# Node-feature scaling and edge placement stage: part of the Scalar and Vector engines' work moved to GpSimd

A Trainium2 kernel in raw Bass, reviewed for correctness before it was run.

## The reference

~~~python
import numpy as np
import jax
import jax.numpy as jnp
def _softmax(x, axis=-1):
    return jax.nn.softmax(x, axis=axis)
def _gelu(x):
    return jax.nn.gelu(x, approximate=True)
def _silu(x):
    return jax.nn.silu(x)
def _sigmoid(x):
    return jax.nn.sigmoid(x)
def _layernorm(x, axis=-1, eps=1e-05):
    m = jnp.mean(x, axis=axis, keepdims=True)
    v = jnp.var(x, axis=axis, keepdims=True)
    return (x - m) / jnp.sqrt(v + eps)
def _scatter_add(tgt, idx, src, axis=0):
    return tgt.at[idx].add(src)
def _segment_sum(src, seg, n):
    return jax.ops.segment_sum(src, seg, n)
kernel_name = 'mk_gnn_resnorm_d2_gnn_r32_0ab05b'
def setup_inputs(seed: int=0):
    np.random.seed(seed)
    _w = jnp.asarray
    def _rec_inputs():
        import jax
        import jax.numpy as jnp
        _gk = jax.random.key(seed)
        x = -0.000202 + 1 * jax.random.normal(jax.random.fold_in(_gk, 1), (50000, 128), jnp.float32)
        src = jax.random.randint(jax.random.fold_in(_gk, 2), (50000,), 0, 50000, jnp.int32)
        dst = jnp.minimum((50000 * jax.random.uniform(jax.random.fold_in(_gk, 3), (50000,)) ** 2.0).astype(jnp.int32), 49999)
        _o = jnp.argsort(dst, stable=True)
        src = src[_o]
        dst = dst[_o]
        return (x, src, dst)
    x, src, dst = _rec_inputs()
    def _L0_gnn_setup():
        import jax, jax.numpy as jnp
        import numpy as np
        N_NODES = 50000
        N_EDGES = 18750
        D_IN = 128
        D_OUT = 128
        BN_EPS = 1e-05
        key = jax.random.key(seed)
        ks = jax.random.split(key, 6)
        X = jax.random.normal(ks[0], (N_NODES, D_IN), dtype=jnp.float32)
        W = jax.random.normal(ks[1], (D_IN, D_OUT), dtype=jnp.float32) * (1.0 / np.sqrt(D_IN))
        Wres = jax.random.normal(ks[2], (D_IN, D_OUT), dtype=jnp.float32) * (1.0 / np.sqrt(D_IN))
        gamma = jnp.ones((D_OUT,), dtype=jnp.float32)
        beta = jnp.zeros((D_OUT,), dtype=jnp.float32)
        src = jax.random.randint(ks[3], (N_EDGES,), 0, N_NODES, dtype=jnp.int32)
        dst = jax.random.randint(ks[4], (N_EDGES,), 0, N_NODES, dtype=jnp.int32)
        return {'X': X, 'W': W, 'Wres': Wres, 'gamma': gamma, 'beta': beta, 'src': src, 'dst': dst}
    _L0_gnn_all = _L0_gnn_setup()
    _L0_gnn_in = {k: v for k, v in _L0_gnn_all.items() if k in ('W', 'Wres', 'gamma', 'beta')}
    del _L0_gnn_all
    def _L1_gnn_setup():
        import jax, jax.numpy as jnp
        import numpy as np
        N = 50000
        E = 25000
        D = 128
        L = 2
        EPS = 1e-05
        def _layer_norm(y, g, b):
            mu = jnp.mean(y, axis=-1, keepdims=True)
            var = jnp.mean((y - mu) ** 2, axis=-1, keepdims=True)
            return (y - mu) * jax.lax.rsqrt(var + EPS) * g + b
        key = jax.random.key(seed)
        ks = jax.random.split(key, 16)
        x = jax.random.normal(ks[0], (N, D), dtype=jnp.float32)
        edge_index = jax.random.randint(ks[1], (2, E), 0, N, dtype=jnp.int64)
        s = 1.0 / np.sqrt(D)
        s2 = 1.0 / np.sqrt(2 * D)
        return {'x': x, 'edge_index': edge_index, 'W_enc': jax.random.normal(ks[2], (D, D), jnp.float32) * s, 'b_enc': jnp.zeros((D,), jnp.float32), 'msg_W1': jax.random.normal(ks[3], (L, D, 2 * D), jnp.float32) * s2, 'msg_b1': jnp.zeros((L, D), jnp.float32), 'msg_W2': jax.random.normal(ks[4], (L, D, D), jnp.float32) * s, 'msg_b2': jnp.zeros((L, D), jnp.float32), 'upd_W': jax.random.normal(ks[5], (L, D, 2 * D), jnp.float32) * s2, 'upd_b': jnp.zeros((L, D), jnp.float32), 'ln_g': jnp.ones((L, D), jnp.float32), 'ln_b': jnp.zeros((L, D), jnp.float32), 'W_out': jax.random.normal(ks[6], (D, D), jnp.float32) * s, 'b_out': jnp.zeros((D,), jnp.float32)}
    _L1_gnn_all = _L1_gnn_setup()
    _L1_gnn_in = {k: v for k, v in _L1_gnn_all.items() if k in ('W_enc', 'b_enc', 'msg_W1', 'msg_b1', 'msg_W2', 'msg_b2', 'upd_W', 'upd_b', 'ln_g', 'ln_b', 'W_out', 'b_out')}
    del _L1_gnn_all
    return {'x': x, 'src': src, 'dst': dst, 'L0_gnn_W': _L0_gnn_in['W'], 'L0_gnn_Wres': _L0_gnn_in['Wres'], 'L0_gnn_gamma': _L0_gnn_in['gamma'], 'L0_gnn_beta': _L0_gnn_in['beta'], 'L1_gnn_W_enc': _L1_gnn_in['W_enc'], 'L1_gnn_b_enc': _L1_gnn_in['b_enc'], 'L1_gnn_msg_W1': _L1_gnn_in['msg_W1'], 'L1_gnn_msg_b1': _L1_gnn_in['msg_b1'], 'L1_gnn_msg_W2': _L1_gnn_in['msg_W2'], 'L1_gnn_msg_b2': _L1_gnn_in['msg_b2'], 'L1_gnn_upd_W': _L1_gnn_in['upd_W'], 'L1_gnn_upd_b': _L1_gnn_in['upd_b'], 'L1_gnn_ln_g': _L1_gnn_in['ln_g'], 'L1_gnn_ln_b': _L1_gnn_in['ln_b'], 'L1_gnn_W_out': _L1_gnn_in['W_out'], 'L1_gnn_b_out': _L1_gnn_in['b_out']}
def reference(x, src, dst, L0_gnn_W, L0_gnn_Wres, L0_gnn_gamma, L0_gnn_beta, L1_gnn_W_enc, L1_gnn_b_enc, L1_gnn_msg_W1, L1_gnn_msg_b1, L1_gnn_msg_W2, L1_gnn_msg_b2, L1_gnn_upd_W, L1_gnn_upd_b, L1_gnn_ln_g, L1_gnn_ln_b, L1_gnn_W_out, L1_gnn_b_out):
    import jax
    import jax.numpy as jnp
    def _L0_gnn_ref(X, W, Wres, gamma, beta, src, dst):
        import jax, jax.numpy as jnp
        import numpy as np
        N_NODES = 50000
        N_EDGES = 18750
        D_IN = 128
        D_OUT = 128
        BN_EPS = 1e-05
        N = X.shape[0]
        ones_e = jnp.ones(src.shape[0], dtype=X.dtype)
        deg_out = jnp.clip(jax.ops.segment_sum(ones_e, src, num_segments=N), 1.0)
        deg_in = jnp.clip(jax.ops.segment_sum(ones_e, dst, num_segments=N), 1.0)
        norm_src = jax.lax.rsqrt(deg_out)[:, None]
        norm_dst = jax.lax.rsqrt(deg_in)[:, None]
        h = X * norm_src
        agg = jax.ops.segment_sum(h[src], dst, num_segments=N)
        agg = agg * norm_dst
        gX = jax.nn.relu(agg @ W)
        gX = gX + jax.nn.relu(X @ Wres)
        mean = jnp.mean(gX, axis=0)
        var = jnp.mean(jnp.square(gX - mean), axis=0)
        out = gamma * (gX - mean) * jax.lax.rsqrt(var + BN_EPS) + beta
        return out
    def _L1_gnn_ref(x, edge_index, W_enc, b_enc, msg_W1, msg_b1, msg_W2, msg_b2, upd_W, upd_b, ln_g, ln_b, W_out, b_out):
        import jax, jax.numpy as jnp
        import numpy as np
        N = 50000
        E = 25000
        D = 128
        L = 2
        EPS = 1e-05
        def _layer_norm(y, g, b):
            mu = jnp.mean(y, axis=-1, keepdims=True)
            var = jnp.mean((y - mu) ** 2, axis=-1, keepdims=True)
            return (y - mu) * jax.lax.rsqrt(var + EPS) * g + b
        h = x @ W_enc.T + b_enc
        row, col = (edge_index[0], edge_index[1])
        n_layers = msg_W1.shape[0]
        for l in range(n_layers):
            m = jnp.concatenate([h[row], h[col]], axis=-1)
            m = jax.nn.relu(m @ msg_W1[l].T + msg_b1[l])
            m = m @ msg_W2[l].T + msg_b2[l]
            agg = jax.ops.segment_sum(m, col, num_segments=h.shape[0])
            upd = jnp.concatenate([h, agg], axis=-1) @ upd_W[l].T + upd_b[l]
            h = _layer_norm(h + upd, ln_g[l], ln_b[l])
        return h @ W_out.T + b_out
    edge_index = jnp.stack([src, dst])
    x = _layernorm(x + _L0_gnn_ref(x, L0_gnn_W, L0_gnn_Wres, L0_gnn_gamma, L0_gnn_beta, src, dst), axis=-1)
    x = _layernorm(x + _L1_gnn_ref(x, edge_index, L1_gnn_W_enc, L1_gnn_b_enc, L1_gnn_msg_W1, L1_gnn_msg_b1, L1_gnn_msg_W2, L1_gnn_msg_b2, L1_gnn_upd_W, L1_gnn_upd_b, L1_gnn_ln_g, L1_gnn_ln_b, L1_gnn_W_out, L1_gnn_b_out), axis=-1)
    return x
_drawn_inputs = setup_inputs
def setup_inputs(seed=0):
    import zlib
    import numpy as np
    out = dict(_drawn_inputs(seed))
    spreads = {'L0_gnn_gamma': (1.0, 0.2),
     'L0_gnn_beta': (0.0, 0.1),
     'L1_gnn_b_enc': (0.0, 0.1),
     'L1_gnn_msg_b1': (0.0, 0.1),
     'L1_gnn_msg_b2': (0.0, 0.1),
     'L1_gnn_upd_b': (0.0, 0.1),
     'L1_gnn_ln_g': (1.0, 0.2),
     'L1_gnn_ln_b': (0.0, 0.1),
     'L1_gnn_b_out': (0.0, 0.1)}
    factors = {}
    for name, (base, spread) in spreads.items():
        noise = np.random.default_rng([zlib.crc32(name.encode()), seed]).standard_normal(out[name].shape)
        drawn = base * np.exp(spread * noise) if base else spread * noise
        out[name] = jnp.asarray(drawn.astype(out[name].dtype))
    for name, factor in factors.items():
        out[name] = (out[name] * factor).astype(out[name].dtype)
    return out
~~~

## The kernel before

This version passed the check below.

Parts that the change does not touch are left out, as marked.

~~~python
from contextlib import ExitStack
import concourse.bass as bass
from concourse import mybir
F32, F16, I32 = mybir.dt.float32, mybir.dt.float16, mybir.dt.int32
ALU, ACT, AX = mybir.AluOpType, mybir.ActivationFunctionType, mybir.AxisListType
P = 128
N, E, D, L = 50000, 50000, 128, 2
J = 4
CH = P * J
NC = -(-N // CH)
NPAD = NC * CH
LAST = (N - (NC - 1) * CH) // J
COLS = NC * J
TP = 392
EFULL = E // TP
EREST = E - EFULL * TP
ESPLIT = EFULL // 16 * 16
SG = 8
SNG = TP // SG
HI, HP, LO = 25, 32, 16
QT = TP // 4
NCHUNK = TP // J
S = 2 * TP
NB = S // 4
RE = 64
RC = 8
RG = 4
HR, QR, BEHIND = 3, 3, 2
XR = 4
HELD = 0
RING = 4
DB, DR = 4, 3
SHARE = 4
PRE = 48
W = P + J
EW = -(-NCHUNK // 3)
EPS = 1e-5
class Mem:
    def semaphore(self, nc, name):
        self.sems.append(nc.alloc_semaphore(self.tag + name))
# ... lines 41 to 58 left out
def is_last(c):
    return isinstance(c, int) and c == NC - 1
def parts(c):
    return LAST if is_last(c) else P
def slot_uses(ring, b):
    return len(range(b, NC, ring))
def finish_degrees(nc, m, dve, k, ps_hist, s_root):
    nc.vector.tensor_scalar(m.norm[:, k, :], ps_hist[:, 0:COLS], 1.0, None, ALU.max).then_inc(s_root, 1)
    dve.wait_ge(s_root, 2)
    nc.vector.reciprocal(m.norm[:, k, :], m.norm[:, k, :])
def rank_stage(nc, m, a):
    with ExitStack() as ctx:
        sem = lambda n: m.semaphore(nc, n)
        sb = lambda n, s, d=F32: ctx.enter_context(nc.sbuf_tensor(m.tag + n, s, d))
        pb = lambda n, k: ctx.enter_context(nc.psum_tensor(m.tag + n, [P, k, 512], F32))
# ... lines 74 to 98 left out
        with nc.Block() as block:
# ... lines 100 to 110 left out
            @block.gpsimd
            def _(pool):
                nc.gpsimd.iota(iota_f[:], pattern=[[1, COLS]], base=0, channel_multiplier=0,
                               allow_small_or_imprecise_dtypes=True).then_inc(s_iota, 1)
                nc.gpsimd.iota(m.lane[:], pattern=[[0, 1]], base=0, channel_multiplier=1,
                               allow_small_or_imprecise_dtypes=True).then_inc(s_iota, 1)
                nc.gpsimd.iota(iota_i[:], pattern=[[1, P]], base=0, channel_multiplier=0).then_inc(s_iota, 1)
                nc.gpsimd.iota(lane_i[:], pattern=[[0, 1]], base=0, channel_multiplier=1).then_inc(s_iota, 1)
                nc.gpsimd.memset(ones[:], 1.0).then_inc(s_const, 1)
                pool.wait_ge(s_const, 1)
                nc.gpsimd.affine_select(out=m.ident[:], in_=ones[:], compare_op=ALU.is_equal, fill=0.0, base=0,
                                        pattern=[[1, P]], channel_multiplier=-1).then_inc(s_const, 1)
# ... lines 123 to 125 left out
            def _(dve):
                links = [0]
                def link(ins):
                    links[0] += 1
                    ins.then_inc(s_chain, 1)
                    dve.wait_ge(s_chain, links[0])
                nc.vector.memset(edge[:], -1).then_inc(s_pad, 1)
                nc.vector.memset(m.eps[:], EPS)
# ... lines 134 to 195 left out
                nc.vector.tensor_tensor(wide[0:HI, :, :], cnt[0:HI, :].unsqueeze(1).to_broadcast([HI, HI, LO]),
                                        m.ident[0:HI, 0:HI].unsqueeze(2).to_broadcast([HI, HI, LO]), ALU.mult).then_inc(s_wide, 1)
                link(nc.vector.tensor_tensor_scan(out=run[:], data0=cnt[:], data1=m.zero_h[:, 0:1].to_broadcast([P, LO]), initial=over[:],
                                                  op0=ALU.add, op1=ALU.add))
# ... lines 200 to 214 left out
                def pick(b):
# ... lines 216 to 218 left out
                    nc.vector.tensor_tensor(picked[:, b % 2, :, :], ps_r[:, b % 2, 0:P].rearrange("p (u l) -> p u l", l=LO),
                                            hot_lo[:, b * SG:b * SG + SG, :], ALU.mult).then_inc(s_pick, 1)
                    dve.wait_ge(s_pick, b + 1)
                    nc.vector.tensor_reduce(m.pos[:, b * SG:b * SG + SG], picked[:, b % 2, :, :], AX.X, ALU.add).then_inc(s_pos, 1)
                def source_hots(b):
                    if b >= 2:
# ... lines 225 to 231 left out
                for b in range(SNG + 2):
                    if b < SNG:
                        source_hots(b)
                    if b >= 2:
                        pick(b - 2)
                dve.wait_ge(s_counted, SNG)
                finish_degrees(nc, m, dve, 0, ps_big[:, 3, :], s_root)
                dve.wait_ge(s_pos, SNG)
                link(nc.vector.tensor_copy(it(0), m.pos[:]))
                nc.vector.tensor_scalar(it(1), it(0), 127, None, ALU.bitwise_and)
# ... lines 242 to 245 left out
            def _(act):
# ... lines 247 to 266 left out
                act.wait_ge(s_root, 1)
                nc.scalar.activation(m.norm[:, 0, :], m.norm[:, 0, :], ACT.Sqrt).then_inc(s_root, 1)
            @block.tensor
            def _(pe):
# ... lines 271 to 285 left out
                def flip(b):
                    if b >= 2:
                        pe.wait_ge(s_turned, b - 1)
                    for k in range(2):
                        t = b * SG + 4 * k
                        last = nc.tensor.matmul(ps_t[:, b % 2, k * P:(k + 1) * P],
                                                hot_hi[:, t:t + 4, :].rearrange("p u h -> p (u h)"), m.ident_h[:], start=True, stop=True)
                    last.then_inc(s_turn, 1)
                def equal(b):
                    pe.wait_ge(s_turned, b + 1)
                    for k in range(2):
                        q = 2 * b + k
                        if q >= 3:
                            pe.wait_ge(s_same, q - 2)
                        for u in range(4):
                            part, to = hi_t[:, b % 3, u, k, :], ps_big[:, q % 3, u * P:(u + 1) * P]
                            nc.tensor.matmul(to, m.ident_h[:], neg_h[:], start=True, stop=False)
                            last = nc.tensor.matmul(to, part, part, start=False, stop=True)
                        last.then_inc(s_eq, 1)
                def rank(b):
                    pe.wait_ge(s_same, 2 * b + 2)
                    if b >= 2:
                        pe.wait_ge(s_pick, b - 1)
                    for k in range(2):
                        for u in range(4):
                            t = b * SG + 4 * k + u
                            to = ps_r[:, b % 2, (4 * k + u) * LO:(4 * k + u + 1) * LO]
                            nc.tensor.matmul(to, same[:, b % 2, 4 * k + u, :], hot_lo[:, t, :], start=True, stop=False)
                            for d in range(2):
                                last = nc.tensor.matmul(to, hi_t[:, b % 3, u, k, :], base_h[:, d, :, t // 4], start=False, stop=d == 1)
                    last.then_inc(s_rank, 1)
                def count(b):
                    pe.wait_ge(s_hot, b + 1)
                    for u in range(SG):
                        last = nc.tensor.matmul(ps_big[:, 3, 0:COLS], low[:, b % 2, u, :], high[:, b % 2, u, :], start=b == 0 and u == 0,
                                                stop=b == SNG - 1 and u == SG - 1)
                    last.then_inc(s_counted, 1)
                for b in range(SNG + 2):
                    if b < SNG:
                        flip(b)
                    if 1 <= b <= SNG:
                        equal(b - 1)
                    if b >= 2:
                        rank(b - 2)
                    if 1 <= b <= SNG:
                        count(b - 1)
def place_stage(nc, m, x):
    R = 4
    with ExitStack() as ctx:
        sem = lambda n: m.semaphore(nc, n)
        sb = lambda n, s, d=F32: ctx.enter_context(nc.sbuf_tensor(m.tag + n, s, d))
        pb = lambda n: ctx.enter_context(nc.psum_tensor(m.tag + n, [P, 512], F32))
        ints = sb("ints", [P, 7, TP], I32)
        hot_p, hot_q = sb("hot_p", [P, 2, SG, P], F16), sb("hot_q", [P, 2, SG, COLS], F16)
        val1, val2 = sb("val1", [P, 2, SG, P], F16), sb("val2", [P, 2, SG, P], F16)
        xin, h = sb("xin", [P, R, CH]), sb("h", [P, R, CH])
        ps_v1, ps_v2 = pb("ps_v1"), pb("ps_v2")
        s_chain, s_h = sem("s_chain"), sem("s_h")
        s_x, s_out = [sem(f"s_x{r}") for r in range(R)], [sem(f"s_out{r}") for r in range(R)]
        s_hot_p, s_hot_q, s_val, s_put, s_got = sem("s_hot_p"), sem("s_hot_q"), sem("s_val"), sem("s_put"), sem("s_got")
        with nc.Block() as block:
            @block.sync
            def _(sp):
                def load(c):
                    if c >= R:
                        sp.wait_ge(s_h, c - R + 1)
                    sp.dma_start(xin[0:parts(c), c % R, :], chunk_rows(x, c)).then_inc(s_x[c % R], 16)
                for c in range(R):
                    load(c)
                for c in range(NC):
                    sp.wait_ge(s_h, c + 1)
                    sp.dma_start(chunk(m.table_h, c), h[:, c % R, :]).then_inc(s_out[c % R], 16)
                    if c + R - 1 < NC and c >= 1:
                        load(c + R - 1)
                for b in range(R):
                    sp.wait_ge(s_out[b], 16 * slot_uses(R, b))
            @block.vector
            def _(dve):
                links = [0]
                def link(ins):
                    links[0] += 1
                    ins.then_inc(s_chain, 1)
                    dve.wait_ge(s_chain, links[0])
                def scale(c):
                    dve.wait_ge(s_x[c % R], 16 * (c // R + 1))
                    if c >= R:
                        dve.wait_ge(s_out[c % R], 16 * (c // R))
                    k = parts(c)
                    rows = lambda t: t[0:k, c % R, :].rearrange("p (j d) -> p j d", j=J)
                    nc.vector.tensor_tensor(rows(h), rows(xin), m.norm[0:k, 0, c * J:(c + 1) * J].unsqueeze(2).to_broadcast([k, J, D]),
                                            ALU.mult).then_inc(s_h, 1)
                for g in range(SNG):
                    if g >= 2:
                        dve.wait_ge(s_val, g - 1)
                    nc.vector.tensor_tensor(hot_p[:, g % 2, :, :], m.iota[:, 0:P].unsqueeze(1).to_broadcast([P, SG, P]),
                                            m.pos_low[:, g * SG:g * SG + SG].unsqueeze(2).to_broadcast([P, SG, P]), ALU.is_equal).then_inc(s_hot_p, 1)
                    scale(2 * g)
                    if g >= 2:
                        dve.wait_ge(s_put, g - 1)
                    for u in range(SG):
                        t = g * SG + u
                        last = nc.vector.tensor_scalar(hot_q[:, g % 2, u, :], m.iota[:], m.pos_high[:, t:t + 1], None, ALU.is_equal)
                    last.then_inc(s_hot_q, 1)
                    scale(2 * g + 1)
                dve.wait_ge(s_got, 1)
                it = lambda k: ints[:, k, :]
                nc.vector.tensor_copy(it(0), ps_v1[:, 0:TP])
                link(nc.vector.tensor_copy(it(1), ps_v2[:, 0:TP]))
                nc.vector.tensor_scalar(it(2), it(0), 5, None, ALU.arith_shift_left)
                link(nc.vector.tensor_scalar(it(4), it(1), 2048, None, ALU.add))
                nc.vector.tensor_scalar(it(5), it(4), 7, None, ALU.arith_shift_right)
                link(nc.vector.tensor_scalar(it(6), it(4), 127, None, ALU.bitwise_and))
                nc.vector.tensor_tensor(m.esrc[:], it(2), it(5), ALU.add)
                nc.vector.tensor_copy(m.elocal[:], it(6))
            @block.gpsimd
            def _(pool):
                nc.gpsimd.memset(m.ring[:].rearrange("p (r w) -> p r w", w=W)[:, :, D:W], 1.0)
            @block.scalar
            def _(act):
                for g in range(SNG):
                    act.wait_ge(s_hot_p, g + 1)
                    if g >= 2:
                        act.wait_ge(s_put, g - 1)
                    for u in range(SG):
                        t = g * SG + u
                        nc.scalar.activation(val1[:, g % 2, u, :], hot_p[:, g % 2, u, :], ACT.Copy, scale=m.v1[:, t:t + 1])
                        last = nc.scalar.activation(val2[:, g % 2, u, :], hot_p[:, g % 2, u, :], ACT.Copy, scale=m.v2[:, t:t + 1])
                    last.then_inc(s_val, 1)
            @block.tensor
            def _(pe):
                for g in range(SNG):
                    pe.wait_ge(s_hot_q, g + 1)
                    pe.wait_ge(s_val, g + 1)
                    for u in range(SG):
                        first, end = g == 0 and u == 0, g == SNG - 1 and u == SG - 1
                        nc.tensor.matmul(ps_v1[:, 0:COLS], val1[:, g % 2, u, :], hot_q[:, g % 2, u, :], start=first, stop=end)
                        last = nc.tensor.matmul(ps_v2[:, 0:COLS], val2[:, g % 2, u, :], hot_q[:, g % 2, u, :], start=first, stop=end)
                    last.then_inc(s_put, 1)
                pe.wait_ge(s_put, SNG)
                pe.sem_inc(s_got, 1)
B2, LG, LB, GAMMA, BETA, BENC = 0, 2, 4, 6, 7, 8
def weight_loads(m, a):
    col = lambda k: m.cols[:, k:k + 1]
    column = lambda v: v.rearrange("(d o) -> d o", o=1)
    row = lambda v: v.rearrange("(o d) -> o d", o=1).to_broadcast([P, D])
    loads = [(m.w0[:], a["L0_gnn_W"]), (m.wres[:], a["L0_gnn_Wres"]), (m.nat[:, 8, :], a["L1_gnn_W_out"]),
             (m.wenc[:], a["L1_gnn_W_enc"])]
    for l in range(L):
        loads += [(m.nat[:, 4 * l:4 * l + 2, :], a["L1_gnn_msg_W1"][l].rearrange("o (k i) -> o k i", k=2)),
                  (m.nat[:, 4 * l + 2:4 * l + 4, :], a["L1_gnn_upd_W"][l].rearrange("o (k i) -> o k i", k=2)),
                  (m.w2[:, l, :], a["L1_gnn_msg_W2"][l]), (col(B2 + l), column(a["L1_gnn_msg_b2"][l])),
                  (col(LG + l), column(a["L1_gnn_ln_g"][l])), (col(LB + l), column(a["L1_gnn_ln_b"][l])),
                  (m.rows[:, 2 * l, :], row(a["L1_gnn_msg_b1"][l])), (m.rows[:, 2 * l + 1, :], row(a["L1_gnn_upd_b"][l]))]
    loads += [(col(GAMMA), column(a["L0_gnn_gamma"])), (col(BETA), column(a["L0_gnn_beta"])),
              (col(BENC), column(a["L1_gnn_b_enc"])), (m.rows[:, 4, :], row(a["L1_gnn_b_out"]))]
    return loads
def plan_stage(nc, m):
    K = TP // 4
    with ExitStack() as ctx:
        sem = lambda n: m.semaphore(nc, n)
        sb = lambda n, s, d=F32: ctx.enter_context(nc.sbuf_tensor(m.tag + n, s, d))
        pb = lambda n, k: ctx.enter_context(nc.psum_tensor(m.tag + n, [P, k, 512], F32))
        step = sb("step", [P, S])
        ones = sb("ones", [P, P])
        ones_h = sb("ones_h", [P, P], F16)
        row_n = sb("row_n", [P, 1 + TP])
        sen_row = sb("sen_row", [P, 1 + TP])
        int_row = sb("int_row", [P, 2, TP], I32)
        cols = sb("cols", [K, 4, 4])
        bound = sb("bound", [K, NCHUNK])
        cnt_w = sb("cnt_w", [K, 4, P])
        ended, ended1, at_e = sb("ended", [K, 4, S]), sb("ended1", [K, 4, S]), sb("at_e", [K, 4, S], F16)
        full = sb("full", [K, 4, NCHUNK])
        local_t = sb("local_t", [K, 4, P], F16)
        e_num = sb("e_num", [K, 4])
        n_s, n_c, e_s, lo, hi, loc, ge, past, within = (sb(n, [P, S]) for n in ("n_s", "n_c", "e_s", "lo", "hi", "loc", "ge", "past", "within"))
        ti = sb("ti", [1, 9, S], I32)
        tf, ends = sb("tf", [1, 3, NCHUNK]), sb("ends", [1, 4, 3 * EW], I32)
        ps_c = pb("ps_c", 4)
        ps_s = [pb("ps_s0", 2), pb("ps_s1", 2)]
        wt, spread = sb("wt", [P, 9, P]), sb("spread", [P, 5, P])
        flat, mean = sb("flat", [S // 7, 7, P], F16), sb("mean", [P, 6, L])
        s_drel, s_flat, s_flat_t, s_d = sem("s_drel"), sem("s_flat"), sem("s_flat_t"), sem("s_d")
        ps_w = [ps_c[:, 3, :], ps_s[0][:, 0, :], ps_s[0][:, 1, :], ps_s[1][:, 0, :], ps_s[1][:, 1, :]]
        s_spread, s_t, s_c, s_m, s_k, s_row = sem("s_spread"), sem("s_t"), sem("s_c"), sem("s_m"), sem("s_k"), sem("s_row")
        s_iota, s_chain, s_cols, s_x, s_n, s_lo, s_hi, s_at, s_loc, s_full, s_rows = (
            sem(n) for n in ("s_iota", "s_chain", "s_cols", "s_x", "s_n", "s_lo", "s_hi", "s_at", "s_loc", "s_full", "s_rows"))
        halves = lambda t: t.rearrange("p (h s) -> p h s", h=2)
        with nc.Block() as block:
            @block.gpsimd
            def _(pool):
                nc.gpsimd.iota(step[:], pattern=[[1, S]], base=0, channel_multiplier=0,
                               allow_small_or_imprecise_dtypes=True).then_inc(s_iota, 1)
                nc.gpsimd.iota(row_n[:], pattern=[[1, 1 + TP]], base=-1, channel_multiplier=0,
                               allow_small_or_imprecise_dtypes=True).then_inc(s_iota, 1)
                nc.gpsimd.iota(e_num[:], pattern=[[K, 4]], base=0, channel_multiplier=1,
                               allow_small_or_imprecise_dtypes=True).then_inc(s_iota, 1)
                nc.gpsimd.iota(bound[:], pattern=[[4 * P, NCHUNK]], base=4 * P, channel_multiplier=0,
                               allow_small_or_imprecise_dtypes=True).then_inc(s_iota, 1)
                nc.gpsimd.memset(ones[:], 1.0).then_inc(s_iota, 1)
                nc.gpsimd.memset(ones_h[:], 1.0).then_inc(s_iota, 1)
                for e in range(PRE):
                    nc.gpsimd.indirect_dma_start(
                        out=m.ring[:, e * W:e * W + P], out_offset=None, in_=m.table_h[:, :],
                        in_offset=bass.IndirectOffsetOnAxis(ap=m.esrc[:, e:e + 1], axis=0)).then_inc(s_row, 16)
                pool.wait_ge(s_row, 16 * PRE)
            @block.vector
            def _(dve):
                links = [0]
                col = lambda k: m.cols[:, k:k + 1]
                def link(ins):
                    links[0] += 1
                    ins.then_inc(s_chain, 1)
                    dve.wait_ge(s_chain, links[0])
                def weights():
                    for k, c in enumerate((BENC, LB, LB + 1, B2, B2 + 1)):
# ... lines 502 to 615 left out
            def _(pe):
# ... lines 617 to 639 left out
                last.then_inc(s_cols, 1)
                pe.wait_ge(s_x, 1)
                part = lambda h: slice(h * (S // 2), h * (S // 2) + S // 2)
                def reduce(to, lhs, what):
# ... lines 644 to 656 left out
                R = S // 7
# ... lines 658 to 662 left out
            def _(act):
                R = S // 7
# ... lines 665 to 670 left out
def edge_stage(nc, m, table, table_q, agg, degrees, x=None):
    F = P + 1 if degrees else P
    AW = W if degrees else P
    AR = 3 if degrees else QR
    where = (lambda j: (j // 2) * 512 + (j % 2) * W) if degrees else (lambda j: j * P)
    with ExitStack() as ctx:
        sem = lambda n: m.semaphore(nc, n)
        sb = lambda n, s, d=F32: ctx.enter_context(nc.sbuf_tensor(m.tag + n, s, d))
        pb = lambda n, k, b=2: ctx.enter_context(nc.psum_tensor(m.tag + n, [P, b, k], F32))
# ... lines 680 to 702 left out
        with nc.Block() as block:
            @block.sync
            def _(sp):
# ... lines 706 to 712 left out
                def landed(c):
                    sp.wait_ge(s_out[c % 2], (32 if degrees else 16) * (c // 2 + 1))
                    if not degrees and c + RC < NCHUNK:
                        sp.wait_ge(s_q[c % 2], 16 * (c // 2 + 1) + (16 * (RC - 1) if c % 2 == 0 else 0))
                    sp.sem_inc(s_n, 1)
                for c in range(NCHUNK):
                    if c % 24 == 0:
                        ends = load(mybir.EngineType.SP, m.chunk_end[0:1, c // 3:c // 3 + 8])
                    at, to = c % RC, turn_back(c)
                    sp.wait_ge(s_chain, third(ends, c) if c < NCHUNK - 1 else S)
                    if degrees:
                        sp.dma_start(agg[to * P:(to + 1) * P, :], acc[:, at * J * W:(at + 1) * J * W]).then_inc(s_out[c % 2], 16)
                        sp.dma_start(m.deg[:, 1, to * J:(to + 1) * J], acc[:, at * J * W:(at + 1) * J * W].rearrange("p (j w) -> p j w", w=W)[:, :, D],
                                     allow_slow_non_contiguous=True).then_inc(s_out[c % 2], 16)
                    else:
                        sp.dma_start(agg[to * P:(to + 1) * P, :], acc[:, at * CH:(at + 1) * CH]).then_inc(s_out[c % 2], 16)
                        if c + RC < NCHUNK:
                            sp.dma_start(q_ring[:, at * CH:(at + 1) * CH], chunk(table_q, turn_back(c + RC))).then_inc(s_q[c % 2], 16)
# ... lines 731 to 733 left out
            @block.gpsimd
            def _(pool):
                if degrees:
                    pool.sem_inc(s_prow, first)
                def landed(g):
                    pool.wait_ge(s_row[g % RG], 64 * (g // RG + 1 - first // RG))
                    pool.sem_inc(s_prow, 1)
                for g in range(first, NCHUNK):
                    if g >= RE // 4:
                        k = g - RE // 4
                        if k % 24 == 0:
                            ends = load(mybir.EngineType.Pool, m.tile_end[0:1, k // 3:k // 3 + 8])
                        pool.wait_ge(s_seg if degrees else s_pq, third(ends, k))
                        pool.sem_inc(s_go, 1)
                    for j in range(4):
# ... lines 749 to 757 left out
            def _(dve):
# ... lines 759 to 761 left out
                def hot(i):
                    if i >= HR:
                        dve.wait_ge(s_seg, i - HR + 1)
                    nc.vector.tensor_tensor(onehot[:, i % HR, :, :], m.iota[:, 0:P].unsqueeze(1).to_broadcast([P, 4, P]),
                                            m.drel[:, 4 * i:4 * i + 4].unsqueeze(2).to_broadcast([P, 4, P]), ALU.is_equal).then_inc(s_hot_v, 1)
                def chain(i):
                    if i % 8 == 0:
# ... lines 769 to 773 left out
                    for j in range(4):
                        s = 4 * i + j
                        to = place[j]
                        if s >= 1:
                            dve.wait_ge(s_chain, s)
                        nc.vector.scalar_tensor_tensor(out=to, in0=to, scalar=m.keep[:, s:s + 1], in1=ps_a[:, i % AR, where(j):where(j) + F],
                                                       op0=ALU.mult, op1=ALU.add).then_inc(s_chain, 1)
                def relu_x(c):
                    dve.wait_ge(s_res, c + 1)
# ... lines 783 to 794 left out
                if degrees:
                    dve.wait_ge(s_n, RC + NCHUNK)
                    nc.vector.tensor_scalar(m.norm[:, 1, :], m.deg[:, 1, :], 1.0, None, ALU.max).then_inc(s_root, 1)
                    dve.wait_ge(s_root, 2)
                    nc.vector.reciprocal(m.norm[:, 1, :], m.norm[:, 1, :])
            @block.scalar
            def _(act):
                if degrees:
                    def load_x(c):
                        if c >= XR:
                            act.wait_ge(s_flip_x, c - XR + 1)
                        act.dma_start(xin[0:parts(c), c % XR, :], chunk_rows(x, c)).then_inc(s_x[c % XR], 16)
                    def copy_x(c):
                        act.wait_ge(s_flip_x, c + 1)
# ... lines 809 to 814 left out
                    def hot_a(i):
# ... lines 816 to 819 left out
                        act.wait_ge(s_gap, 4 * (i - i // SHARE) + 4)
                        nc.scalar.activation(onehot[:, i % HR, :, :], onehot[:, i % HR, :, :], ACT.Relu, bias=m.one[:], scale=-1.0).then_inc(s_hot, 1)
                    for c in range(XR):
                        load_x(c)
# ... lines 824 to 836 left out
                    act.wait_ge(s_root, 1)
                    nc.scalar.activation(m.norm[:, 1, :], m.norm[:, 1, :], ACT.Sqrt).then_inc(s_root, 1)
                else:
                    def load_drel(g):
                        if g >= DR:
                            act.wait_ge(s_turned, 2 * DB * (g - DR + 1))
                        act.dma_start(d_ring[:, g % DR, :], m.table_d[0:1, g * DB * CH:(g + 1) * DB * CH].to_broadcast([P, DB * CH])).then_inc(s_d[g % DR], 16)
                    def turn(i):
                        g = i // DB
# ... lines 846 to 853 left out
                        act.wait_ge(s_turned, 2 * i + 1)
                        nc.scalar.activation(to, to, ACT.Relu, bias=m.one[:], scale=-1.0).then_inc(s_turned, 1)
                    for g in range(DR - 1):
                        load_drel(g)
# ... lines 858 to 867 left out
            def _(pe):
# ... lines 869 to 893 left out
                def segment(i):
                    pe.wait_ge(s_hot_v, i + 1)
                    pe.wait_ge(s_msg, i + 1)
                    if i >= QR:
                        pe.wait_ge(s_chain, 4 * (i - QR + 1))
                    for j in range(4):
                        last = nc.tensor.matmul(ps_a[:, i % QR, j * P:(j + 1) * P], msg[:, i % QR, j * P:(j + 1) * P], onehot[:, i % HR, j, :], start=True, stop=True)
                    last.then_inc(s_seg, 1)
                def sum_rows(i):
# ... lines 903 to 908 left out
                    if i >= AR:
                        pe.wait_ge(s_chain, 4 * (i - AR + 1))
                    pe.wait_ge(s_prow, landed[0])
                    pe.wait_ge(s_n, landed[1])
# ... lines 913 to 915 left out
                def flip_x(c):
                    pe.wait_ge(s_x[c % XR], 16 * (c // XR + 1))
                    if c >= 1:
                        pe.wait_ge(s_x_t, c)
# ... lines 920 to 964 left out
def conv_stage(nc, m):
    with ExitStack() as ctx:
        sem = lambda n: m.semaphore(nc, n)
        sb = lambda n, ring=2: ctx.enter_context(nc.sbuf_tensor(m.tag + n, [P, ring, CH], F32))
        pb = lambda n: ctx.enter_context(nc.psum_tensor(m.tag + n, [P, 2, CH], F32))
        r_in, g_t = (sb(n, RING) for n in ("r_in", "g_t"))
        sum_a = ctx.enter_context(nc.sbuf_tensor(m.tag + "sum_a", [P, RING, J * W], F32))
# ... lines 972 to 976 left out
        with nc.Block() as block:
# ... lines 978 to 998 left out
            @block.gpsimd
            def _(pool):
                wide = lambda b: sum_a[:, b, :].rearrange("p (j w) -> p j w", w=W)
                def scale(c, b, turn):
                    pool.wait_ge(s_sa[b], turn * 16 + 16)
                    if reused(c, RING):
                        pool.wait_ge(s_flip_a, c - (RING - 1))
                    nc.gpsimd.tensor_tensor(rows(agg[:, b, :]), wide(b)[:, :, 0:D],
                                            m.norm[:, 1, bass.ds(c * J, J)].unsqueeze(2).to_broadcast([P, J, D]), ALU.mult).then_inc(s_agg, 1)
                pipelined(pool, [(scale, 0)])
            @block.vector
# ... lines 1010 to 1052 left out
def node_stage(nc, m, x, out, layer):
    conv, final = layer < 0, layer == L - 1
    nxt = layer + 1
    with ExitStack() as ctx:
        sem = lambda n: m.semaphore(nc, n)
        sems = lambda n: [sem(f"{n}{b}") for b in range(RING)]
        sb = lambda n, ring=RING: ctx.enter_context(nc.sbuf_tensor(m.tag + n, [P, ring, CH], F32))
        small = lambda n, k: ctx.enter_context(nc.sbuf_tensor(m.tag + n, [P, 2, J, k], F32))
        one = lambda n, k: ctx.enter_context(nc.sbuf_tensor(m.tag + n, [P, k], F32))
        pbank = lambda n, k: ctx.enter_context(nc.psum_tensor(m.tag + n, [P, k, CH], F32))
# ... lines 1063 to 1083 left out
        with nc.Block() as block:
            @block.sync
            def _(sp):
                if conv:
                    sp.wait_ge(s_pad, 1)
                def load(c, b, turn):
# ... lines 1090 to 1093 left out
                    if conv:
                        if reused(c, RING):
                            sp.wait_ge(s_y, c - (RING - 1))
                        sp.dma_start(in_x[0:parts(c), b, :], chunk_rows(x, c)).then_inc(s_x[b], 16)
                    else:
                        sp.dma_start(in_z[:, b, :], m.table_z[layer][bass.ds(c * P, P), :]).then_inc(s_z[b], 16)
                def load_x1(c, b, turn):
                    if reused(c, RING):
                        sp.wait_ge(s_proj, c - (RING - 1))
                    sp.dma_start(in_x[:, b, :], m.table_z[0][bass.ds(c * P, P), :]).then_inc(s_x[b], 16)
                def store(c, b, turn):
                    if final:
                        sp.wait_ge(s_res, c * J + J)
                        sp.dma_start(chunk_rows(out, c), res[0:parts(c), b, :]).then_inc(s_store["r"][b], 16)
                        return
                    sp.wait_ge(s_z_t, c + 1)
# ... lines 1110 to 1116 left out
            @block.gpsimd
            def _(pool):
                def add_bias(c, b, turn):
                    pool.wait_ge(s_x[b], turn * 16 + 16)
                    nc.gpsimd.tensor_tensor(rows(in_x[:, b, :]), rows(in_x[:, b, :]), over_j(bias[:]), ALU.add).then_inc(s_added, 1)
                def make_extra(c, b, turn):
                    if reused(c, RING):
                        pool.wait_ge(s_y, c - (RING - 1))
                    nc.gpsimd.tensor_tensor(rows(extra[:, b, :]), over_j(m.ub2[:, layer, :]),
                                            m.deg[:, 1, bass.ds(c * J, J)].unsqueeze(2).to_broadcast([P, J, D]), ALU.mult).then_inc(s_extra_m, 1)
                    pool.wait_ge(s_extra_m, c + 1)
                    nc.gpsimd.tensor_tensor(rows(extra[:, b, :]), rows(extra[:, b, :]), over_j(m.bu[:, layer, :]), ALU.add).then_inc(s_extra, 1)
                if conv:
                    pool.wait_ge(s_bias, 2)
                    pipelined(pool, [(add_bias, 0)])
                else:
                    pipelined(pool, [(make_extra, 0)])
            @block.scalar
            def _(act):
# ... lines 1136 to 1145 left out
                def norm_y(c, b, turn):
# ... lines 1147 to 1149 left out
                    for j in range(J):
                        src, dst = y[:, b, j * D:(j + 1) * D], z[:, b, j * D:(j + 1) * D]
                        if conv:
                            nc.scalar.activation(dst, src, ACT.Identity, scale=rstd[:, b % 2, j, :], bias=shift[:, b % 2, j, :]).then_inc(s_norm, 1)
                        else:
                            nc.scalar.activation(dst, src, ACT.Copy, scale=rstd[:, b % 2, j, :]).then_inc(s_norm, 1)
                def norm_v(c, b, turn):
                    act.wait_ge(s_rstd2, c + 1)
                    if reused(c, RING):
                        act.wait_ge(s_store["r"][b], turn * 16)
                    for j in range(J):
                        nc.scalar.activation(res[:, b, j * D:(j + 1) * D], v[:, b, j * D:(j + 1) * D], ACT.Copy,
                                             scale=rstd2[:, b % 2, j, :]).then_inc(s_res, 1)
                def copy_z(c, b, turn):
                    act.wait_ge(s_flip_z, c + 1)
# ... lines 1165 to 1186 left out
            def _(pe):
# ... lines 1188 to 1218 left out
                def project(c, b, turn):
                    pe.wait_ge(s_z_t, c + 1)
                    if final:
                        pe.wait_ge(s_x[b], turn * 16 + 16)
                    if reused(c, 2):
                        pe.wait_ge(s_v if final else s_out_q, c - 1)
# ... lines 1225 to 1241 left out
            def _(dve):
# ... lines 1243 to 1266 left out
                def make_v(c, b, turn):
                    dve.wait_ge(s_proj, c + 1)
                    if reused(c, RING):
                        dve.wait_ge(s_res, c * J - J * (RING - 1))
                    nc.vector.tensor_tensor(rows(v[:, b, :]), rows(ps_q[:, b % 2, :]), over_j(m.bout[:]), ALU.add).then_inc(s_v, 1)
                def statistics(src, st, ready, s_stat, c, b):
                    dve.wait_ge(ready, c + 1)
# ... lines 1274 to 1283 left out
                def offset_y(c, b, turn):
# ... lines 1285 to 1287 left out
                    nc.vector.scalar_tensor_tensor(out=shift[:, b % 2, :, :], in0=mv[:, b % 2, :, 0:1], scalar=-1.0, in1=rstd[:, b % 2, :, :],
                                                   op0=ALU.mult, op1=ALU.mult).then_inc(s_shift, 1)
                stats_y = lambda c, b, turn: statistics(y, st, s_y, s_stat, c, b)
                moments_y = lambda c, b, turn: moments(st, mv, s_stat, s_aggr, c, b)
# ... lines 1292 to 1295 left out
                def evacuate_p(c, b, turn):
                    dve.wait_ge(s_proj, c + 1)
                    if reused(c, RING):
                        dve.wait_ge(s_store["p"][b], turn * 16)
                    nc.vector.tensor_tensor(rows(p_out[:, b, :]), rows(ps_p[:, b % 2, :]), over_j(m.bp[:, nxt, :]), ALU.add).then_inc(s_out_p, 1)
                if final:
                    pipelined(dve, [(invert_y, 3), (invert_v, 8), (make_y, 1), (make_v, 6), (stats_y, 1), (stats_v, 6), (moments_y, 1), (moments_v, 6)])
# ... lines 1303 to 1306 left out
def build(nc, a, out):
    m = Mem()
    table = lambda n, r, w: nc.dram_tensor(n, [r, w], F32, kind="Internal").ap()
# ... lines 1310 to 1313 left out
    m.table_d = nc.dram_tensor("table_d", [1, S * P], F16, kind="Internal").ap()
    m.table_s, m.table_t = table("table_s", NC * P, J * W), table("table_t", NC * P, CH)
    with ExitStack() as ctx:
        sb = lambda n, s, d=F32: ctx.enter_context(nc.sbuf_tensor(n, s, d))
# ... lines 1318 to 1344 left out
        with nc.sbuf_tensor("held", [P, slot_uses(RING, HELD) * CH], F32) as m.held:
# ... lines 1346 to 1351 left out
def kernel(**inputs):
# ... lines 1353 to 1357 left out
    for name, value in inputs.items():
        value = np.ascontiguousarray(value)
        arrays[f"in_{name}"] = value
        a[name] = nc.dram_tensor(f"in_{name}", value.shape, mybir.dt.from_np(value.dtype), kind="ExternalInput").ap()
    out = nc.dram_tensor("out_0", (N, D), F32, kind="ExternalOutput").ap()
# ... lines 1363 to 1365 left out
~~~

## The change

The placement stage has a busy Vector engine and a busy Scalar engine while GpSimd is nearly idle after one memset. The change gives GpSimd the odd chunks of the `x * norm` scaling, and in three groups of every seven it also builds `val2` as one broadcast multiply in place of eight activations. `s_h` becomes one semaphore per chunk parity, so that each has a single incrementing engine. A new `s_val2` tells TensorE when the GpSimd groups are ready, and tells the Vector engine when `hot_p` may be overwritten.

~~~diff
--- before.py
+++ after.py
@@ -330,8 +330,10 @@
                     if 1 <= b <= SNG:
                         count(b - 1)
 def place_stage(nc, m, x):
     R = 4
+    by_pool = lambda g: g % 7 in (1, 3, 5)
+    pool_groups = lambda g: sum(by_pool(k) for k in range(g + 1))
     with ExitStack() as ctx:
         sem = lambda n: m.semaphore(nc, n)
         sb = lambda n, s, d=F32: ctx.enter_context(nc.sbuf_tensor(m.tag + n, s, d))
         pb = lambda n: ctx.enter_context(nc.psum_tensor(m.tag + n, [P, 512], F32))
@@ -339,22 +341,23 @@
         hot_p, hot_q = sb("hot_p", [P, 2, SG, P], F16), sb("hot_q", [P, 2, SG, COLS], F16)
         val1, val2 = sb("val1", [P, 2, SG, P], F16), sb("val2", [P, 2, SG, P], F16)
         xin, h = sb("xin", [P, R, CH]), sb("h", [P, R, CH])
         ps_v1, ps_v2 = pb("ps_v1"), pb("ps_v2")
-        s_chain, s_h = sem("s_chain"), sem("s_h")
+        s_chain, s_h = sem("s_chain"), [sem("s_h0"), sem("s_h1")]
         s_x, s_out = [sem(f"s_x{r}") for r in range(R)], [sem(f"s_out{r}") for r in range(R)]
         s_hot_p, s_hot_q, s_val, s_put, s_got = sem("s_hot_p"), sem("s_hot_q"), sem("s_val"), sem("s_put"), sem("s_got")
+        s_val2 = sem("s_val2")
         with nc.Block() as block:
             @block.sync
             def _(sp):
                 def load(c):
                     if c >= R:
-                        sp.wait_ge(s_h, c - R + 1)
+                        sp.wait_ge(s_h[c % 2], (c - R) // 2 + 1)
                     sp.dma_start(xin[0:parts(c), c % R, :], chunk_rows(x, c)).then_inc(s_x[c % R], 16)
                 for c in range(R):
                     load(c)
                 for c in range(NC):
-                    sp.wait_ge(s_h, c + 1)
+                    sp.wait_ge(s_h[c % 2], c // 2 + 1)
                     sp.dma_start(chunk(m.table_h, c), h[:, c % R, :]).then_inc(s_out[c % R], 16)
                     if c + R - 1 < NC and c >= 1:
                         load(c + R - 1)
                 for b in range(R):
@@ -372,12 +375,14 @@
                         dve.wait_ge(s_out[c % R], 16 * (c // R))
                     k = parts(c)
                     rows = lambda t: t[0:k, c % R, :].rearrange("p (j d) -> p j d", j=J)
                     nc.vector.tensor_tensor(rows(h), rows(xin), m.norm[0:k, 0, c * J:(c + 1) * J].unsqueeze(2).to_broadcast([k, J, D]),
-                                            ALU.mult).then_inc(s_h, 1)
+                                            ALU.mult).then_inc(s_h[c % 2], 1)
                 for g in range(SNG):
                     if g >= 2:
                         dve.wait_ge(s_val, g - 1)
+                        if by_pool(g - 2):
+                            dve.wait_ge(s_val2, pool_groups(g - 2))
                     nc.vector.tensor_tensor(hot_p[:, g % 2, :, :], m.iota[:, 0:P].unsqueeze(1).to_broadcast([P, SG, P]),
                                             m.pos_low[:, g * SG:g * SG + SG].unsqueeze(2).to_broadcast([P, SG, P]), ALU.is_equal).then_inc(s_hot_p, 1)
                     scale(2 * g)
                     if g >= 2:
@@ -385,9 +390,8 @@
                     for u in range(SG):
                         t = g * SG + u
                         last = nc.vector.tensor_scalar(hot_q[:, g % 2, u, :], m.iota[:], m.pos_high[:, t:t + 1], None, ALU.is_equal)
                     last.then_inc(s_hot_q, 1)
-                    scale(2 * g + 1)
                 dve.wait_ge(s_got, 1)
                 it = lambda k: ints[:, k, :]
                 nc.vector.tensor_copy(it(0), ps_v1[:, 0:TP])
                 link(nc.vector.tensor_copy(it(1), ps_v2[:, 0:TP]))
@@ -399,24 +403,40 @@
                 nc.vector.tensor_copy(m.elocal[:], it(6))
             @block.gpsimd
             def _(pool):
                 nc.gpsimd.memset(m.ring[:].rearrange("p (r w) -> p r w", w=W)[:, :, D:W], 1.0)
+                for g in range(SNG):
+                    if by_pool(g):
+                        pool.wait_ge(s_hot_p, g + 1)
+                        nc.gpsimd.tensor_tensor(val2[:, g % 2, :, :], hot_p[:, g % 2, :, :],
+                                                m.v2[:, g * SG:g * SG + SG].unsqueeze(2).to_broadcast([P, SG, P]), ALU.mult).then_inc(s_val2, 1)
+                    c = 2 * g + 1
+                    pool.wait_ge(s_x[c % R], 16 * (c // R + 1))
+                    if c >= R:
+                        pool.wait_ge(s_out[c % R], 16 * (c // R))
+                    k = parts(c)
+                    rows = lambda t: t[0:k, c % R, :].rearrange("p (j d) -> p j d", j=J)
+                    nc.gpsimd.tensor_tensor(rows(h), rows(xin), m.norm[0:k, 0, c * J:(c + 1) * J].unsqueeze(2).to_broadcast([k, J, D]),
+                                            ALU.mult).then_inc(s_h[c % 2], 1)
             @block.scalar
             def _(act):
                 for g in range(SNG):
                     act.wait_ge(s_hot_p, g + 1)
                     if g >= 2:
                         act.wait_ge(s_put, g - 1)
                     for u in range(SG):
                         t = g * SG + u
-                        nc.scalar.activation(val1[:, g % 2, u, :], hot_p[:, g % 2, u, :], ACT.Copy, scale=m.v1[:, t:t + 1])
-                        last = nc.scalar.activation(val2[:, g % 2, u, :], hot_p[:, g % 2, u, :], ACT.Copy, scale=m.v2[:, t:t + 1])
+                        last = nc.scalar.activation(val1[:, g % 2, u, :], hot_p[:, g % 2, u, :], ACT.Copy, scale=m.v1[:, t:t + 1])
+                        if not by_pool(g):
+                            last = nc.scalar.activation(val2[:, g % 2, u, :], hot_p[:, g % 2, u, :], ACT.Copy, scale=m.v2[:, t:t + 1])
                     last.then_inc(s_val, 1)
             @block.tensor
             def _(pe):
                 for g in range(SNG):
                     pe.wait_ge(s_hot_q, g + 1)
                     pe.wait_ge(s_val, g + 1)
+                    if by_pool(g):
+                        pe.wait_ge(s_val2, pool_groups(g))
                     for u in range(SG):
                         first, end = g == 0 and u == 0, g == SNG - 1 and u == SG - 1
                         nc.tensor.matmul(ps_v1[:, 0:COLS], val1[:, g % 2, u, :], hot_q[:, g % 2, u, :], start=first, stop=end)
                         last = nc.tensor.matmul(ps_v2[:, 0:COLS], val2[:, g % 2, u, :], hot_q[:, g % 2, u, :], start=first, stop=end)
~~~

## The check

The check is the build for the chip, then a run in the instruction-level simulator with its race detector on. The run must end, and the outputs must be finite and agree with the reference within bounds. The ways it can end:

A. it passes
B. a data race: two accesses to the same memory (SBUF, PSUM or DRAM) that nothing orders, a PSUM bank conflict among them
C. a semaphore race: a wait that different increments can meet, or an increment or clear that is not ordered with a wait and can change what the wait sees
D. deadlock or hang: instructions wait on each other for ever, whether the build finds the cycle, the simulator stops, or the run times out
E. NaN or inf turns up in an output or on the way
F. wrong values: finite, but they differ from the reference by more than the check allows
G. a read of memory that was never written or still holds another tile's data, or an access out of bounds
H. the build refuses the kernel: no space, an operand or instruction that the hardware rules do not allow, or a check of the builder such as low-precision accumulation
I. the chip stops the program with an error

## The review, before the run

The sizes are `TP = 392`, `SG = 8`, `SNG = 49`, `NC = 98`, `R = 4`. `by_pool` selects groups 1, 3, 5, 8, 10, 12 and so on, 21 in all.

**`val2`, two slots, the riskiest buffer.** Its writers are now ACT or Pool, and PE reads it. Write to read is ordered: PE waits `s_val2 >= pool_groups(g)`, which counts Pool groups up to and including g.

Reuse is the other direction. Group g writes slot `g % 2`, which PE reads in group g-2, so the writer needs `s_put >= g - 1`. ACT has that wait: `act.wait_ge(s_put, g - 1)`. Pool's only wait before its multiply is `pool.wait_ge(s_hot_p, g + 1)`.

The question is whether that wait implies the other through the Vector engine:
- `hot_p(g)` follows `dve.wait_ge(s_val, g - 1)`. This says ACT finished group g-2, and ACT itself had only waited for `s_put >= g - 3` there.
- `hot_p(g)` also follows the `s_val2` wait for group g-2, which is Pool's own earlier work.
- In trip g-1 the Vector engine waited `s_put >= g - 2`, so PE has finished group g-3.
- The wait `s_put >= g - 1` of trip g comes after `hot_p(g)` and `scale(2 * g)`, too late to count.

Pool's own history adds nothing. Its chunk 2g-1 waits on `s_x` and `s_out`, which lead through SP to `s_h` from the Vector engine and Pool in earlier trips, never to PE group g-2.

Take g = 3. Pool may write `val2[:, 1]` once `s_hot_p` is 4. That needs `s_val >= 2`, `s_val2 >= 1` and, from trip 2, `s_put >= 1`. PE group 1 needs `s_hot_q >= 2`, `s_val >= 2` and `s_val2 >= 1`, so it may only just have begun its 16 matmuls. It reads `val2[:, 1, u, :]` while Pool overwrites the slot.

The same holds for all 20 Pool groups after group 1. The overlap is plausible in time too: the `s_val` increment that releases `hot_p(g)` can also be the one that releases PE group g-2.

**`hot_p`.** ACT's reads are covered by `s_val >= g - 1` and Pool's by `s_val2 >= pool_groups(g - 2)`. Safe.

**`val1`, `hot_q`.** ACT and the Vector engine keep their `s_put` waits. In a Pool group `last` is the eighth `val1` activation, so `s_val` still rises once per group. ACT writing `val2` after a Pool group is covered by its own `s_put` wait.

**`s_h`.** Even chunks raise `s_h[0]`, odd ones `s_h[1]`, 49 each. The store waits `c // 2 + 1`. `load(c)` waits `(c - R) // 2 + 1`, and c-4 has the same parity. Correct, with one incrementer each.

**`xin`, `h`.** Pool waits `s_x` and, from c = 4, `s_out` with the counts the Vector engine used. Slots 1 and 3 belong to Pool, 0 and 2 to the Vector engine. Chunk 97 uses 84 partitions, and its tail in `h` holds old data as before.

**Pool to Pool.** The Trainium skill's "GPSIMD Engine Reference" warns that consecutive Pool instructions do not synchronise the cores. Here no Pool instruction reads what an earlier one wrote on other partitions. Safe from that hazard, and Pool's rewrites of its own `val2` and `h` slots are ordered through the Vector engine's `s_val2` waits and Pool's `s_out` waits.

**`m.norm`, `m.v2`.** They are written in an earlier block. ACT already read `m.v2` across that boundary, and conv_stage has Pool read `m.norm`.

**Deadlock.** SP loads chunk c+3 after storing chunk c. Pool's `s_hot_p` wait depends only on earlier groups. No cycle found.

**Legality and numerics.** Every GpSimd operand is in SBUF. The multiply's small integers should fit fp16 exactly, as they did through ACT. PSUM use and accumulation flags are unchanged.

Least trust: the GpSimd write `nc.gpsimd.tensor_tensor(val2[:, g % 2, :, :], ...)` against PE's read two groups earlier.

A 6%, B 86%, C 1%, D 1%, E 0.5%, F 3%, G 0.5%, H 2%, I 0%.
Forecast: B.

## The result

The version failed with a data race.

~~~text
RaceCondition: Single-core race (core 0)
WRITE(place_val2) without proper synchronization with prior op READ(place_val2) which is PE instruction #2864, but this WRITE is only synchronized with PE instructions through #2862.
Prior Instruction I-6796 :  PE Matmult out=[dt.float32@place_ps_v2_set:[[512, 128], [1, 392]]] in=[dt.float16@place_hot_q_set+3136:[[6272, 128], [1, 392]], dt.float16@place_val2_set+1024:[[2048, 128], [1, 128]]] start_tensor_calc=False stop_tensor_calc=False tile_size=(128, 128) tile_position=(0, 0) 
Current Instruction I-5881 :  PL TensorTensor wait:S[place_s_hot_p]>=4 out=[dt.float16@place_val2_set+1024:[[2048, 128], [1, 1024]]] in=[dt.float16@place_hot_p_set+1024:[[2048, 128], [1, 1024]], dt.float32@v2_set+24:[[392, 128], [1, 8], [0, 128]]] op=AluOpType.mult  update:S[place_s_val2]++1
~~~

## The repair

A later version passed the same check. Against the failing version:

~~~diff
--- before.py
+++ after.py
@@ -401,18 +401,20 @@
                 link(nc.vector.tensor_scalar(it(6), it(4), 127, None, ALU.bitwise_and))
                 nc.vector.tensor_tensor(m.esrc[:], it(2), it(5), ALU.add)
                 nc.vector.tensor_copy(m.elocal[:], it(6))
             @block.gpsimd
             def _(pool):
                 nc.gpsimd.memset(m.ring[:].rearrange("p (r w) -> p r w", w=W)[:, :, D:W], 1.0)
                 for g in range(SNG):
                     if by_pool(g):
                         pool.wait_ge(s_hot_p, g + 1)
+                        if g >= 2:
+                            pool.wait_ge(s_put, g - 1)
                         nc.gpsimd.tensor_tensor(val2[:, g % 2, :, :], hot_p[:, g % 2, :, :],
                                                 m.v2[:, g * SG:g * SG + SG].unsqueeze(2).to_broadcast([P, SG, P]), ALU.mult).then_inc(s_val2, 1)
                     c = 2 * g + 1
                     pool.wait_ge(s_x[c % R], 16 * (c // R + 1))
                     if c >= R:
                         pool.wait_ge(s_out[c % R], 16 * (c // R))
                     k = parts(c)
                     rows = lambda t: t[0:k, c % R, :].rearrange("p (j d) -> p j d", j=J)
                     nc.gpsimd.tensor_tensor(rows(h), rows(xin), m.norm[0:k, 0, c * J:(c + 1) * J].unsqueeze(2).to_broadcast([k, J, D]),
~~~

## Why

The fault is in the GpSimd loop of `place_stage`. Before writing `val2[:, g % 2, :, :]`, Pool has only the wait `pool.wait_ge(s_hot_p, g + 1)`. `val2` has two slots, and TensorE reads slot `g % 2` in group g-2. The writer therefore needs proof that those matmuls are done, which is `s_put >= g - 1`.

Before the change only the Scalar engine wrote `val2`, behind `act.wait_ge(s_put, g - 1)`. The change gave the write to another engine in three groups of seven and did not give it that wait.

The message pins the trip. `wait:S[place_s_hot_p]>=4` means g + 1 = 4, so g = 3. The output at `place_val2_set+1024` is slot 1, since one slot is 8 × 128 = 1024 elements. The prior read starts at the same offset, with `place_hot_q_set+3136`, and 8 × 392 = 3136 is slot 1 as well. The reader of slot 1 before group 3 is PE group 1, and its `u = 0` slice lies at that start.

What Pool inherits through `s_hot_p >= 4` is the Vector engine's history up to `hot_p(3)`:
- In trip 3, `dve.wait_ge(s_val, g - 1)` is `s_val >= 2`. The Scalar engine has finished group 1, which says nothing about PE group 1.
- In trip 3, `dve.wait_ge(s_val2, pool_groups(g - 2))` is `s_val2 >= 1`, Pool's own write in group 1.
- In trip 2, the `s_put` wait ahead of the `hot_q` writes is `s_put >= 1`, so PE group 0 is done.
- The trip 3 wait `s_put >= 2`, which would have covered group 1, stands after `hot_p(3)`.

So Pool is ordered after PE group 0 only. The message agrees: the write is synchronised through PE instruction #2862, and the read is #2864. That gap fits #2862 being the last matmul of group 0, with group 1's first `val1` matmul next and its first `val2` matmul at #2864. It holds if the numbers count matmuls one after another, which the message does not state.

Pool's earlier trip adds no order. In trip 2 it scales chunk 5, waiting for `s_x[1] >= 32` and `s_out[1] >= 16`. SP issues `load(5)` after the store of chunk 2, which waits for `s_h[0] >= 2`, that is `scale(2)` in the Vector engine's trip 1. No PE group 1 lies on that path.

The repair is two lines in front of the multiply: `if g >= 2:` and `pool.wait_ge(s_put, g - 1)`. `s_put` is raised by the last matmul of each group, and TensorE is its only incrementer here. At g = 3 the wait is for 2, so PE groups 0 and 1 are complete. Group 1, the first Pool group, is the first user of its slot and needs no wait.

This cures the fault: it orders exactly the write and the reads that were free. It makes no cycle, because PE group g-2 needs only Pool work up to group g-2. The later version passed, so under this check the split of `s_h`, the odd-chunk scaling on Pool, the `s_val2` counts and the GpSimd operands can stand as they are. The diff has no other line.

The message reports one race. The same missing order holds by the code for the 19 later Pool groups, but no run reported them one by one. How far the two accesses overlapped in time is not shown.

## On a chip

It can do harm on a chip: Pool may replace `val2` of group g-2 while TensorE still reads it, so `ps_v2` gets values of other edges and `m.esrc` and `m.elocal` come out wrong, with `m.esrc` used as the index of an indirect DMA. This rests on the code and on the Trainium skill's "Trainium Architecture — The Big Picture", which says that engines run independently unless a semaphore orders them. Whether the accesses actually meet depends on timing, and no chip run is shown.

## The review in hindsight

The review forecast B and named the pair that the tool reported: the GpSimd write of `val2` against PE's read two groups earlier. The deciding step was to ask whether `s_hot_p` carries PE's progress, and to place the Vector engine's waits against `hot_p(g)`: the `s_put >= g - 1` wait of trip g "comes after `hot_p(g)` and `scale(2 * g)`, too late to count". Working g = 3 with numbers gave `s_hot_p` of 4 and only `s_put >= 1` inherited, which matches the tool's wait value and fits its synchronisation limit.

One statement was too broad. "`hot_p(g)` also follows the `s_val2` wait for group g-2" holds only where `by_pool(g - 2)` is true. For g = 8, group 6 is not a Pool group, so that wait is absent and the Scalar engine wrote that slot. The conclusion is unaffected, since neither the `s_val` wait nor the `s_val2` wait covers PE group g-2.

Its clearances of `s_h`, `xin`, `h`, `hot_p`, deadlock and operand legality are consistent with the later version, which kept those parts and passed.

## What to carry to other kernels

When part of a buffer's writes moves to another engine, list every wait the old writer had and decide for each whether the new writer needs its own copy. Two orders are needed: data ready for the reader, and slot free for the writer. For `val2`, the new completion semaphore `s_val2` gives only the first. Beyond that engine's own work, a wait on a third engine's semaphore carries only what that engine had waited for, directly or through others, before the increment, so a wait it makes later in the same trip does not count.
